# A change to a kernel

A Trainium2 kernel in raw Bass. Each change is traced through the code before it is run; then its result is given, and at the end why.

## The inputs

From the reference program:

~~~python
kernel_name = 'mk_conv_seq_d1_conv_nchw64_c0af1e'
_drawn_inputs = setup_inputs
def setup_inputs(seed: int = 0):
    np.random.seed(seed)
    _w = jnp.asarray
    def _rec_inputs():
        import jax
        import jax.numpy as jnp
        _gk = jax.random.key(seed)
        x = -0.000125 + 0.9999 * jax.random.normal(jax.random.fold_in(_gk, 1), (2, 64, 512, 512), jnp.float32)
        return x
    x = _rec_inputs()
    def _L0_conv_setup():
        import jax, jax.numpy as jnp
        import numpy as np
        from jax import lax
        _REC_LO = np.array([0.23037781330885523, 0.7148465705525415, 0.6308807679295904, -0.02798376941698385, -0.18703481171888114, 0.030841381835986965, 0.032883011666982945, -0.010597401784997278], dtype=np.float32)
        _DEC_LO = _REC_LO[::-1].copy()
        _DEC_HI = (_REC_LO * np.array([-1.0, 1.0] * 4, dtype=np.float32)).copy()
        _FLEN = 8
        _K = 0.1
        _LN_EPS = 1e-05
        def _dwt_last(x):
            pad = [(0, 0)] * (x.ndim - 1) + [(_FLEN - 1, _FLEN - 1)]
            xe = jnp.pad(x, pad, mode='symmetric')[..., 1:]
            L = xe.shape[-1]
            lhs = xe.reshape(-1, 1, L)
            rhs = jnp.stack([jnp.asarray(_DEC_LO[::-1]), jnp.asarray(_DEC_HI[::-1])])[:, None, :]
            y = lax.conv_general_dilated(lhs, rhs, window_strides=(2,), padding='VALID')
            y = y.reshape(x.shape[:-1] + (2, y.shape[-1]))
            return (y[..., 0, :], y[..., 1, :])
        def _dwt_axis(x, axis):
            x = jnp.swapaxes(x, axis, -1)
            a, d = _dwt_last(x)
            return (jnp.swapaxes(a, axis, -1), jnp.swapaxes(d, axis, -1))
        key = jax.random.key(seed)
        k1, k2, k3 = jax.random.split(key, 3)
        B, C, H, W = (2, 64, 512, 512)
        x = jax.random.normal(k1, (B, C, H, W), dtype=jnp.float32)
        conv_w = jax.random.normal(k2, (C, C), dtype=jnp.float32) * (1.0 / np.sqrt(C))
        conv_b = jax.random.normal(k3, (C,), dtype=jnp.float32) * 0.01
        ln_w = jnp.ones((C,), dtype=jnp.float32)
        ln_b = jnp.zeros((C,), dtype=jnp.float32)
        return {'x': x, 'conv_w': conv_w, 'conv_b': conv_b, 'ln_w': ln_w, 'ln_b': ln_b}
    _L0_conv_all = _L0_conv_setup()
    _L0_conv_in = {k: v for k, v in _L0_conv_all.items() if k in ('conv_w', 'conv_b', 'ln_w', 'ln_b', )}
    del _L0_conv_all
    return {
        "x": x,
        "L0_conv_conv_w": _L0_conv_in["conv_w"],
        "L0_conv_conv_b": _L0_conv_in["conv_b"],
        "L0_conv_ln_w": _L0_conv_in["ln_w"],
        "L0_conv_ln_b": _L0_conv_in["ln_b"],
    }
def setup_inputs(seed=0):
    import zlib
    import numpy as np
    out = dict(_drawn_inputs(seed))
    spreads = {'L0_conv_ln_w': (1.0, 0.2), 'L0_conv_ln_b': (0.0, 0.1)}
    factors = {'L0_conv_conv_b': 5.937}
    for name, (base, spread) in spreads.items():
        noise = np.random.default_rng([zlib.crc32(name.encode()), seed]).standard_normal(out[name].shape)
        drawn = base * np.exp(spread * noise) if base else spread * noise
        out[name] = jnp.asarray(drawn.astype(out[name].dtype))
    for name, factor in factors.items():
        out[name] = (out[name] * factor).astype(out[name].dtype)
    return out
~~~

## The kernel

This version passes the check below.

~~~python
from contextlib import ExitStack
import concourse.bass as bass
from concourse import mybir
import numpy as np
F32 = mybir.dt.float32
F32R = mybir.dt.float32r
ALU = mybir.AluOpType
ACT = mybir.ActivationFunctionType
AX = mybir.AxisListType
B, C, H, W = 2, 64, 512, 512
P = 128
NIMG = B * C
TAPS = 8
L = (H + TAPS - 1) // 2
NB = H // P
BW = P // 2 + 3
HALF = P + 3
LAP = 2 * HALF - L
K_GATE = 0.1
LN_EPS = 1e-5
GATE_ONE = 1.0 + 1e-8 / K_GATE ** 2
MB = 88
MSTART = [0, MB, 2 * HALF - MB]
MPAD = L + 2
SEG = [(0, 172), (172, 170), (342, 170)]
SEGLOW = [0, 86, L - MB]
PAIRS = L + 1
RG = 4
TPS = B * RG
STEPS = PAIRS // RG
TRIPS = STEPS // 2
WCOLS = 2 * RG
VB = 4
LOW = P // VB // 2
M_LAG = 3
Z_LAG = 5
LAG = TPS + 6
def filter_bands():
    lo = np.array([0.23037781330885523, 0.7148465705525415, 0.6308807679295904, -0.02798376941698385,
                   -0.18703481171888114, 0.030841381835986965, 0.032883011666982945,
                   -0.010597401784997278], dtype=np.float32)
    hi = (lo * np.array([-1.0, 1.0] * 4, dtype=np.float32))[::-1]
    full = np.zeros((2, L, H), np.float32)
    for f, taps in enumerate((lo, hi)):
        for n in range(L):
            for k in range(TAPS):
                i = 2 * n - (TAPS - 2) + k
                i = -1 - i if i < 0 else 2 * H - 1 - i if i >= H else i
                full[f, n, i] += taps[k]
    bands = np.zeros((P, NB, 2, BW), np.float32)
    for q in range(NB):
        bands[:, q] = full[:, q * BW - 3 * q:q * BW - 3 * q + BW, q * P:(q + 1) * P].transpose(2, 0, 1)
    return bands
def lerp(n):
    s = (n + 0.5) * L / H - 0.5
    i = int(np.floor(s))
    f = s - i
    return i, (0.0 if i < 0 else 1.0 if i + 1 >= L else 1.0 - f), (1.0 if i < 0 else 0.0 if i + 1 >= L else f)
def column_upsampler():
    up = np.zeros((MB, W), np.float32)
    for (w0, n), low in zip(SEG, SEGLOW):
        for w in range(w0, w0 + n):
            i, a, b = lerp(w)
            for k, v in ((i, a), (i + 1, b)):
                if v:
                    up[k - low, w] = v
    return up
def first_row(pair):
    return (8097 * pair - 2000) // 4096
def row_weights():
    f = np.zeros((2, C, PAIRS, 2), np.float32)
    seen = np.zeros(H, int)
    for pair in range(PAIRS):
        for g in range(2):
            h = tile_row(pair) + g
            i, a, b = lerp(h)
            if i + 1 == pair:
                seen[h] += 1
                f[0, :, pair, g], f[1, :, pair, g] = -a, -b
    assert (seen == 1).all()
    return f.reshape(P, 2 * PAIRS)
def tile_row(pair):
    return 0 if pair == 0 else H - 2 if pair == PAIRS - 1 else first_row(pair)
def selectors():
    p = np.arange(P)
    mean = np.zeros((P, TPS // VB, P // VB), np.float32)
    spread = np.zeros((P, TPS, P), np.float32)
    for v in range(TPS // VB):
        for at in (0, LOW):
            mean[p, v, at + 2 * v + p // C] = 1.0 / C
    for t in range(TPS):
        for at in (0, LOW):
            spread[at + P // VB * (t % VB) + 2 * (t // VB) + p // C, t, p] = 1.0
    minus_low = -(p % (P // VB) >= LOW).astype(np.float32)[:, None]
    return mean, spread, minus_low
def build(nc, x, conv_wt, conv_b, ln_w, ln_b, c_bands, c_up, c_rows, c_mean, c_spread, c_low, out):
    m_dram = nc.dram_tensor("m_scratch", (NIMG, MPAD, L), F32, kind="Internal").ap()
    x_img = x.rearrange("b c (q p) w -> (b c) p q w", p=P)
    x_rows_of = x.rearrange("b c h w -> b h c w")
    out_rows_of = out.rearrange("b c h w -> b h c w")
    with ExitStack() as ctx:
        def sb(name, shape, dt=F32):
            return ctx.enter_context(nc.sbuf_tensor(name, shape, dt))
        def sem(name):
            return ctx.enter_context(nc.semaphore(name))
        bands = sb("bands", [P, NB, 2, BW])
        up_in = sb("up_in", [MB, W])
        up_w = sb("up_w", [MB, W], F32R)
        rows_f = sb("rows_f", [P, 2 * PAIRS])
        mean_sel = sb("mean_sel", [P, TPS // VB, P // VB])
        spread_sel = sb("spread_sel", [P, TPS, P], F32R)
        minus_low = sb("minus_low", [P, 1])
        gate_one = sb("gate_one", [P, 1])
        ln_eps = sb("ln_eps", [P, 1])
        zero_row = sb("zero_row", [P, L])
        w_t = sb("w_t", [P, C])
        w_sum = sb("w_sum", [P, 1])
        w_cent = sb("w_cent", [P, C])
        b_rows = sb("b_rows", [P, C])
        b_sum = sb("b_sum", [P, 1])
        b_col = sb("b_col", [P, 1])
        b_cent = sb("b_cent", [P, 1])
        lnw_col = sb("lnw_col", [P, 1])
        lnb_col = sb("lnb_col", [P, 1])
        rec = sb("rec", [MB, 2, 3, L])
        resid = sb("resid", [MB, 3, L])
        scaled = sb("scaled", [MB, 3, L])
        x_rows = sb("x_rows", [P, 2, B, RG // 2, 2, W])
        m_out = sb("m_out", [MB, 2, 3, L])
        m_rows = sb("m_rows", [P, 2, B, RG, L])
        w_rows = sb("w_rows", [P, 2, WCOLS, C])
        q_hi = sb("q_hi", [MB, 2, 3, P], F32R)
        q_lo = sb("q_lo", [MB, 2, 3, P], F32R)
        y_sq = sb("y_sq", [P, 2 * VB, W])
        y = sb("y", [P, 2, TPS, W])
        z = sb("z", [P, 2, TPS, W])
        def part(tensor, rows, at, shape):
            dims = [chr(ord("a") + i) for i in range(len(tensor.shape) - 1)]
            flat = tensor[:].rearrange(f"p {' '.join(dims)} -> p ({' '.join(dims)})")
            n = int(np.prod(shape))
            to = [chr(ord("a") + i) for i in range(len(shape))]
            ap = flat[0:rows, at:at + n].rearrange(f"p ({' '.join(to)}) -> p {' '.join(to)}",
                                                   **dict(zip(to[:-1], shape[:-1])))
            return ap, at + n
        x_in, _ = part(y, P, 0, (2, NB, W))
        hfilt, _ = part(x_rows, P, 2 * TPS * W - 2 * NB * 2 * 2 * HALF, (2, NB, 2, 2 * HALF))
        spread_in, _ = part(x_rows, P, 0, (TPS, P))
        sq, _ = part(y_sq, MB, 0, (3, 2, L))
        uv, at = part(z, MB, 0, (2, 3, 2, L))
        det, at = part(z, MB, at, (2, 3, L))
        energy, at = part(z, MB, at, (3, L))
        logd, _ = part(z, MB, at, (3, L))
        var = sb("var", [P, W])
        lvar = sb("lvar", [P, W])
        r_try = sb("r_try", [P, W])
        vr = sb("vr", [P, W])
        vrr = sb("vrr", [P, W])
        rstd = sb("rstd", [P, W])
        r_hi = sb("r_hi", [P, W], F32R)
        r_parts = sb("r_parts", [P, 2, W], F32R)
        banks = ctx.enter_context(nc.psum_tensor("banks", [P, 8, 512], F32))
        bands_in = sem("bands_in")
        const_in = sem("const_in")
        cleared = sem("cleared")
        pads_out = sem("pads_out")
        dve_chain = sem("dve_chain")
        ready = sem("ready")
        x_landed = [sem(f"x_landed{i}") for i in range(2)]
        m_stored = [sem(f"m_stored{i}") for i in range(2)]
        h_done = sem("h_done")
        h_act = sem("h_act")
        h_dve = sem("h_dve")
        folded = sem("folded")
        w_done = sem("w_done")
        uv_done = sem("uv_done")
        sq_done = sem("sq_done")
        det_done = sem("det_done")
        energy_done = sem("energy_done")
        log_done = sem("log_done")
        rec_done = sem("rec_done")
        resid_done = sem("resid_done")
        scaled_done = sem("scaled_done")
        m_done = sem("m_done")
        xr_landed = [[sem(f"xr_landed{i}{b}") for b in range(B)] for i in range(2)]
        mr_landed = [[sem(f"mr_landed{i}{b}") for b in range(B)] for i in range(2)]
        z_stored = [sem(f"z_stored{b}") for b in range(B)]
        wr_done = sem("wr_done")
        q_done = sem("q_done")
        qhi_done = sem("qhi_done")
        q_copied = sem("q_copied")
        y_done = sem("y_done")
        ysq_done = sem("ysq_done")
        y_copied = sem("y_copied")
        v_done = sem("v_done")
        var_done = sem("var_done")
        lvar_done = sem("lvar_done")
        rtry_done = sem("rtry_done")
        vr_done = sem("vr_done")
        vrr_done = sem("vrr_done")
        rstd_done = sem("rstd_done")
        rhi_done = sem("rhi_done")
        r_done = sem("r_done")
        bc_done = sem("bc_done")
        norm_done = sem("norm_done")
        relu_done = [sem(f"relu_done{b}") for b in range(B)]
        NCONST = 10
        WREADY = 1
        block = ctx.enter_context(nc.Block())
        def h_bank(col_block):
            pair = banks[:, 2 * (col_block % 2):2 * (col_block % 2) + 2, 0:2 * HALF]
            return pair.rearrange("p h (f n) -> p h f n", f=2)
        def w_bank(row_block):
            return banks[0:MB, 4 + 2 * (row_block % 2):6 + 2 * (row_block % 2), 0:L]
        def q_bank(t):
            return banks[0:MB, t % 2, 0:3 * P].rearrange("p (s m) -> p s m", s=3)
        def y_bank(t):
            return banks[:, 2 + t % 4, :]
        v_bank = banks[:, 6, :]
        def z_tile(k):
            return z[:, k // TPS % 2, k % TPS, :]
        bc_bank = banks[:, 7, :]
        @block.sync
        def _(sp):
            def load_image(i, u):
                sp.dma_start(x_in[:, u], x_img[i]).then_inc(x_landed[u], 16)
            sp.dma_start(bands[:], c_bands).then_inc(bands_in, 16)
            load_image(0, 0)
            for dst, src in ((up_in[:], c_up), (rows_f[:], c_rows),
                             (mean_sel[:], c_mean), (spread_in, c_spread), (minus_low[:], c_low)):
                sp.dma_start(dst, src).then_inc(const_in, 16)
            sp.dma_start(w_t[:], bass.AP(conv_wt.tensor, 0, [[0, 2], [C, C], [1, C]])).then_inc(const_in, 16)
            for col, src in ((b_col, conv_b), (lnw_col, ln_w), (lnb_col, ln_b)):
                sp.dma_start(col[:], bass.AP(src.tensor, 0, [[0, 2], [1, C], [1, 1]])).then_inc(const_in, 16)
            sp.dma_start(b_rows[:], bass.AP(conv_b.tensor, 0, [[0, P], [1, C]])).then_inc(const_in, 16)
            sp.wait_ge(cleared, 1)
            sp.dma_start(m_dram[:, 0, :], zero_row[:]).then_inc(pads_out, 16)
            sp.dma_start(m_dram[:, MPAD - 1, :], zero_row[:]).then_inc(pads_out, 16)
            load_image(1, 1)
            def store_m(i2, u):
                sp.wait_ge(m_done, 2 * i2 + u + 1)
                for k, at, rows, n in ((0, 0, MB, 0), (1, 0, P - MB, MB),
                                       (1, HALF - MB, L - MB - P, P), (2, 0, MB, L - MB)):
                    sp.dma_start(m_dram[2 * i2 + u, 1 + n:1 + n + rows, :],
                                 m_out[at:at + rows, u, k, :]).then_inc(m_stored[u], 16)
            def images(p, store=True):
                for u in range(2):
                    sp.wait_ge(h_done, 8 * p + NB * u - NB)
                    load_image(2 * p + u, u)
                    if store:
                        store_m(p - M_LAG, u)
            for p in range(1, M_LAG):
                images(p, store=False)
            with sp.Fori(M_LAG, NIMG // 2) as p:
                images(p)
            def load_x(step, u, t):
                b, r = t // RG, t % RG
                pair = RG * step + r
                low = tile_row(pair) if isinstance(step, int) else first_row(pair)
                if not (isinstance(step, int) and step < 2):
                    sp.wait_ge(y_done, TPS * step - 2 * TPS + t + 1)
                sp.dma_start(x_rows[r % 2 * C:(r % 2 + 1) * C, u, b, r // 2],
                             x[b, :, bass.ds(low, 2), :]).then_inc(xr_landed[u][b], 16)
            def load_m(step, u, b):
                if not (isinstance(step, int) and step < 2):
                    sp.wait_ge(q_done, TPS * step - 2 * TPS + RG * b + RG)
                for s in range(2):
                    src = m_dram[b * C:(b + 1) * C, bass.ds(RG * step + s, RG), :]
                    sp.dma_start(m_rows[s * C:(s + 1) * C, u, b], src).then_inc(mr_landed[u][b], 16)
            for t in range(RG):
                load_x(0, 0, t)
            sp.wait_ge(pads_out, 32)
            for u in range(2):
                sp.wait_ge(m_stored[u], 4 * 16 * (C // 2))
            for u in range(2):
                load_m(u, u, 0)
            for i2 in range(NIMG // 2 - M_LAG, NIMG // 2 - 1):
                for u in range(2):
                    store_m(i2, u)
            sp.wait_ge(w_done, 3 * (NIMG - 1))
            for t in range(RG, TPS):
                load_x(0, 0, t)
            sp.wait_ge(w_done, 3 * NIMG)
            for t in range(TPS):
                load_x(1, 1, t)
            for u in range(2):
                store_m(NIMG // 2 - 1, u)
            for u in range(2):
                sp.wait_ge(m_stored[u], 4 * 16 * (NIMG // 2))
            for u in range(2):
                load_m(u, u, 1)
            def step(n, u):
                for t in range(TPS):
                    if t % RG == 0:
                        load_m(n, u, t // RG)
                    load_x(n, u, t)
            for n in range(2, 6):
                step(n, n % 2)
            with sp.Fori(3, TRIPS) as p:
                for u in range(2):
                    step(2 * p + u, u)
            step(STEPS - 1, 0)
        @block.gpsimd
        def _(pool):
            def store_z(step, u, j):
                b, r = j % B, j // B
                t = RG * b + r
                pool.wait_ge(relu_done[b], 16 * RG * step + 16 * (r + 1))
                if not (isinstance(step, int) and step == 0 and r == 0):
                    pool.wait_ge(z_stored[b], 32 * RG * step + 32 * r)
                low, halves = first_row(RG * step + r), (0, 1)
                if isinstance(step, int):
                    low = tile_row(RG * step + r)
                    if RG * step + r == PAIRS - 1:
                        halves = (1,)
                for g in halves:
                    pool.dma_start(out[b, :, bass.ds(low + g, 1), :].rearrange("c h w -> c (h w)"),
                                   z[g * C:(g + 1) * C, u, t, :]).then_inc(z_stored[b], 32 // len(halves))
            def step(n, u):
                for j in range(TPS):
                    store_z(n, u, j)
            step(0, 0)
            step(1, 1)
            with pool.Fori(1, TRIPS) as p:
                for u in range(2):
                    step(2 * p + u, u)
            step(STEPS - 1, 0)
            for b in range(B):
                pool.wait_ge(z_stored[b], 32 * PAIRS)
        @block.tensor
        def _(pe):
            def h_filters(i2, u, first=False):
                pe.wait_ge(x_landed[u], 16 * i2 + 16)
                for q in range(NB):
                    if not (first and q < 2):
                        done = 8 * i2 + NB * u + q - 1
                        pe.wait_ge(h_act, done)
                        pe.wait_ge(h_dve, done)
                    o = h_bank(q)
                    for k in range(NB):
                        n = 64 * (k % 2)
                        last = nc.tensor.matmul(o[:, k // 2, :, n:n + BW], x_in[:, u, k, q * P:(q + 1) * P],
                                                bands[:, k], start=(k % 2 == 0), stop=(k % 2 == 1),
                                                skip_group_check=True)
                    last.then_inc(h_done, 1)
            def w_filters(i2, u, first=False):
                pe.wait_ge(folded, 2 * i2 + u + 1)
                for k in range(3):
                    if not (first and k < 2):
                        done = 6 * i2 + 3 * u + k - 1
                        pe.wait_ge(uv_done, done)
                    o = w_bank(3 * u + k)
                    for f in range(2):
                        for q in range(NB):
                            last = nc.tensor.matmul(o[:, f, 64 * q:64 * q + BW],
                                                    hfilt[:, u, q, 1 - f, MSTART[k]:MSTART[k] + MB],
                                                    bands[:, q, f, :], start=(q == 0), stop=(q == NB - 1),
                                                    skip_group_check=True)
                    last.then_inc(w_done, 1)
            pe.wait_ge(bands_in, 16)
            h_filters(0, 0, first=True)
            h_filters(0, 1)
            w_filters(0, 0, first=True)
            h_filters(1, 0)
            w_filters(0, 1)
            with pe.Fori(1, NIMG // 2 - 1) as p:
                h_filters(p, 1)
                w_filters(p, 0)
                h_filters(p + 1, 0)
                w_filters(p, 1)
            h_filters(NIMG // 2 - 1, 1)
            w_filters(NIMG // 2 - 1, 0)
            w_filters(NIMG // 2 - 1, 1)
            def conv_m(p, k):
                p, k = p + k // (2 * TPS), k % (2 * TPS)
                u, b, r = k // TPS, k % TPS // RG, k % RG
                if r == 0:
                    pe.wait_ge(mr_landed[u][b], 2 * 16 * p + 2 * 16)
                if k % TPS == 0:
                    pe.wait_ge(wr_done, 2 * p + u + 1)
                if not (isinstance(p, int) and p == 0 and k < 2):
                    pe.wait_ge(q_copied, 2 * TPS * p + k - 1)
                for s in range(3):
                    last = nc.tensor.matmul(q_bank(k)[:, s, :], m_rows[:, u, b, r, SEGLOW[s]:SEGLOW[s] + MB],
                                            w_rows[:, u, 2 * r:2 * r + 2, :].rearrange("p g c -> p (g c)"),
                                            start=True, stop=True)
                last.then_inc(q_done, 1)
            def conv_x_ready(p, k):
                u, b, r = k // TPS, k % TPS // RG, k % RG
                if r == 0:
                    pe.wait_ge(xr_landed[u][b], 16 * RG * p + 16 * RG)
                if not (isinstance(p, int) and p == 0 and k < 4):
                    pe.wait_ge(y_copied, 2 * TPS * p + k - 2)
            def conv_x(k):
                u, b, r = k // TPS, k % TPS // RG, k % RG
                for g in range(2):
                    for t in range(2):
                        rows = slice(t * C, (t + 1) * C)
                        nc.tensor.matmul(y_bank(k + t)[g * C:(g + 1) * C, :], w_cent[rows, :],
                                         x_rows[rows, u, b, r // 2, g, :],
                                         start=True, stop=False, skip_group_check=True)
            def up(p, k):
                o = y_bank(k)
                pe.wait_ge(q_copied, 2 * TPS * p + k + 1)
                for s, (w0, n) in enumerate(SEG):
                    for part in (q_hi, q_lo):
                        last = nc.tensor.matmul(o[:, w0:w0 + n], part[:, k % 2, s, :], up_w[:, w0:w0 + n],
                                                start=False, stop=(s == 2 and part is q_lo), skip_group_check=True)
                last.then_inc(y_done, 1)
            def variances(p, k):
                u, v = (k % (2 * TPS)) // TPS, k % TPS // VB
                pe.wait_ge(ysq_done, 2 * TPS * p + k + VB)
                if v == 0 and not (isinstance(p, int) and p == 0 and k < TPS):
                    pe.wait_ge(var_done, 2 * p + k // TPS)
                for t in range(VB):
                    rows = slice(P // VB * t, P // VB * (t + 1))
                    last = nc.tensor.matmul(v_bank[rows, :], mean_sel[:, v, :], y_sq[:, (k + t) % (2 * VB), :],
                                            start=(v == 0), stop=(v == TPS // VB - 1))
                last.then_inc(v_done, 1)
            def spread(p, k, first=False):
                u, t = (k % (2 * TPS)) // TPS, k % TPS
                if t == 0:
                    pe.wait_ge(r_done, 2 * p + k // TPS + 1)
                if not (first and k < 1):
                    pe.wait_ge(norm_done, 2 * TPS * p + k)
                nc.tensor.matmul(bc_bank, spread_sel[:, t, :], r_parts[:, u, :],
                                 start=True, stop=True).then_inc(bc_done, 1)
            def trip(p, first=False, last=False):
                tiles = TPS if last else 2 * TPS
                for k in range(tiles):
                    if k % VB == 2 and not (first and k == 2):
                        variances(p, k - 2 - VB)
                    if k % 2 == 0:
                        conv_x_ready(p, k)
                    if not (last and k == tiles - 1):
                        conv_m(p, k + 1)
                    if k % 2 == 0:
                        conv_x(k)
                    if not (first and k < LAG):
                        spread(p, k - LAG, first)
                    up(p, k)
            pe.wait_ge(ready, WREADY)
            for bank_user in (h_act, h_dve):
                pe.wait_ge(bank_user, NB * NIMG)
            pe.wait_ge(uv_done, 3 * NIMG)
            conv_m(0, 0)
            trip(0, first=True)
            with pe.Fori(1, TRIPS) as p:
                trip(p)
            trip(TRIPS, last=True)
            variances(TRIPS, TPS - VB)
            for k in range(TPS - LAG, TPS):
                spread(TRIPS, k)
        @block.scalar
        def _(act):
            nc.scalar.preload_act_table_set("natural_log_exp_and_others")
            act.wait_ge(cleared, 1)
            def copy_h(i2, u, q):
                act.wait_ge(h_done, 8 * i2 + NB * u + q + 1)
                if q == 0 and not (isinstance(i2, int) and i2 == 0):
                    act.wait_ge(w_done, 6 * i2 + 3 * u - 3)
                nc.scalar.copy(hfilt[:, u, q, :, 0:HALF], h_bank(q)[:, 0]).then_inc(h_act, 1)
            def copy_uv(i2, u, k):
                act.wait_ge(w_done, 6 * i2 + 3 * u + k + 1)
                if k == 0 and not (isinstance(i2, int) and i2 == 0):
                    act.wait_ge(det_done, 2 * i2 + u - 1)
                    act.wait_ge(sq_done, 2 * i2 + u - 1)
                nc.scalar.copy(uv[:, u, k], w_bank(3 * u + k)).then_inc(uv_done, 1)
            def squares(i2, u):
                act.wait_ge(uv_done, 6 * i2 + 3 * u + 3)
                if not (isinstance(i2, int) and i2 == 0 and u == 0):
                    act.wait_ge(energy_done, 2 * i2 + u)
                nc.scalar.activation(sq, uv[:, u], ACT.Square, scale=1.0 / K_GATE).then_inc(sq_done, 1)
            def log(i2, u):
                act.wait_ge(energy_done, 2 * i2 + u + 1)
                if not (isinstance(i2, int) and i2 == 0 and u == 0):
                    act.wait_ge(rec_done, 2 * i2 + u)
                nc.scalar.activation(logd, energy, ACT.Ln, bias=gate_one[0:MB, :]).then_inc(log_done, 1)
            def exp(i2, u):
                act.wait_ge(log_done, 2 * i2 + u + 1)
                if not (isinstance(i2, int) and i2 == 0):
                    act.wait_ge(m_done, 2 * i2 + u - 1)
                nc.scalar.activation(rec[:, u], logd, ACT.Exp, scale=-1.0).then_inc(rec_done, 1)
            def step(i2, u, before=True, after=True):
                n2, b2, v = i2 + u, i2 - 1 + u, 1 - u
                for q in range(NB):
                    if after:
                        copy_h(n2, v, q)
                    if before and q == 1:
                        squares(b2, v)
                for k in range(3):
                    copy_uv(i2, u, k)
                    if before and k == 0:
                        log(b2, v)
                    if before and k == 1:
                        exp(b2, v)
            for q in range(NB):
                copy_h(0, 0, q)
            step(0, 0, before=False)
            step(0, 1)
            step(1, 0)
            step(1, 1)
            with act.Fori(2, NIMG // 2 - 1) as p:
                step(p, 0)
                step(p, 1)
            step(NIMG // 2 - 1, 0)
            step(NIMG // 2 - 1, 1, after=False)
            squares(NIMG // 2 - 1, 1)
            log(NIMG // 2 - 1, 1)
            exp(NIMG // 2 - 1, 1)
            def copy_q(p, k):
                act.wait_ge(q_done, 2 * TPS * p + k + 1)
                if not (isinstance(p, int) and p == 0 and k < 2):
                    act.wait_ge(y_done, 2 * TPS * p + k - 1)
                nc.scalar.copy(q_hi[:, k % 2], q_bank(k)).then_inc(qhi_done, 1)
            def square_y(p, k):
                act.wait_ge(y_copied, 2 * TPS * p + k + 1)
                if k % VB == 0 and not (isinstance(p, int) and p == 0 and k < 2 * VB):
                    act.wait_ge(v_done, 2 * TPS // VB * p + k // VB - 1)
                nc.scalar.activation(y_sq[:, k % (2 * VB), :], y[:, k // TPS, k % TPS, :], ACT.Square
                                     ).then_inc(ysq_done, 1)
            def first_rsqrt(n, u, first):
                act.wait_ge(v_done, TPS // VB * n + TPS // VB)
                if not first:
                    act.wait_ge(rstd_done, n)
                nc.scalar.activation(lvar[:], v_bank, ACT.Ln, bias=ln_eps[:]).then_inc(lvar_done, 1)
                act.wait_ge(lvar_done, n + 1)
                nc.scalar.activation(r_try[:], lvar[:], ACT.Exp, scale=-0.5).then_inc(rtry_done, 1)
            def relu(p, k):
                act.wait_ge(norm_done, 2 * TPS * p + k + 1)
                zt = z_tile(k)
                nc.scalar.activation(zt, zt, ACT.Relu, scale=lnw_col[:], bias=lnb_col[:]
                                 ).then_inc(relu_done[k % TPS // RG], 16)
            def trip(p, first=False, last=False):
                tiles = TPS if last else 2 * TPS
                for k in range(tiles):
                    if not (last and k == tiles - 1):
                        copy_q(p, k + 1)
                    if k % TPS == 2 and not (first and k == 2):
                        first_rsqrt(2 * p + k // TPS - 1, 1 - k // TPS, first)
                    if k >= 1:
                        square_y(p, k - 1)
                    elif not first:
                        square_y(p - 1, 2 * TPS - 1)
                    if k >= LAG:
                        relu(p, k - LAG)
                    elif not first:
                        relu(p - 1, k - LAG + 2 * TPS)
            act.wait_ge(ready, WREADY)
            copy_q(0, 0)
            trip(0, first=True)
            with act.Fori(1, TRIPS) as p:
                trip(p)
            trip(TRIPS, last=True)
            square_y(TRIPS, TPS - 1)
            first_rsqrt(STEPS - 1, 0, False)
            for k in range(TPS - LAG, TPS):
                relu(TRIPS, k)
        @block.vector
        def _(dve):
            nc.vector.memset(gate_one[:], GATE_ONE)
            nc.vector.memset(ln_eps[:], LN_EPS)
            nc.vector.memset(zero_row[:], 0.0).then_inc(cleared, 1)
            def copy_h(i2, u, q):
                dve.wait_ge(h_done, 8 * i2 + NB * u + q + 1)
                if q == 0 and not (isinstance(i2, int) and i2 == 0):
                    dve.wait_ge(w_done, 6 * i2 + 3 * u - 3)
                nc.vector.tensor_copy(hfilt[:, u, q, :, HALF:2 * HALF], h_bank(q)[:, 1]).then_inc(h_dve, 1)
            def fold(i2, u):
                dve.wait_ge(h_act, 8 * i2 + NB * u + NB)
                dve.wait_ge(h_dve, 8 * i2 + NB * u + NB)
                both = hfilt[:, u, :, :, HALF:HALF + LAP]
                nc.vector.tensor_tensor(both, both, hfilt[:, u, :, :, HALF - LAP:HALF], ALU.add).then_inc(folded, 1)
            def detail(i2, u):
                dve.wait_ge(uv_done, 6 * i2 + 3 * u + 3)
                if not (isinstance(i2, int) and i2 == 0):
                    dve.wait_ge(scaled_done, 2 * i2 + u - 1)
                nc.vector.tensor_tensor(det[:, u], uv[:, u, :, 0, :], uv[:, u, :, 1, :], ALU.add).then_inc(det_done, 1)
            def energies(i2, u):
                dve.wait_ge(sq_done, 2 * i2 + u + 1)
                if not (isinstance(i2, int) and i2 == 0 and u == 0):
                    dve.wait_ge(resid_done, 2 * i2 + u)
                nc.vector.tensor_tensor(energy, sq[:, :, 0, :], sq[:, :, 1, :], ALU.add).then_inc(energy_done, 1)
            def gate(i2, u, part):
                n = 2 * i2 + u + 1
                if part == 0:
                    dve.wait_ge(rec_done, n)
                    nc.vector.scalar_tensor_tensor(resid[:], energy, GATE_ONE, rec[:, u],
                                                   ALU.add, ALU.mult).then_inc(resid_done, 1)
                if part == 1:
                    dve.wait_ge(resid_done, n)
                    dve.wait_ge(det_done, n)
                    nc.vector.scalar_tensor_tensor(scaled[:], resid[:], -2.0, det[:, u],
                                                   ALU.add, ALU.mult).then_inc(scaled_done, 1)
                if part == 2:
                    dve.wait_ge(scaled_done, n)
                    if not (isinstance(i2, int) and i2 == 0):
                        dve.wait_ge(m_stored[u], 4 * 16 * i2)
                    nc.vector.tensor_tensor(m_out[:, u], scaled[:], rec[:, u], ALU.mult).then_inc(m_done, 1)
            def step(i2, u, before=True, after=True):
                n2, b2, v = i2 + u, i2 - 1 + u, 1 - u
                two_before = not (isinstance(i2, int) and i2 == 0)
                for q in range(NB):
                    if after:
                        copy_h(n2, v, q)
                    if two_before and q == 1:
                        gate(i2 - 1, u, 0)
                    if before and q == 2:
                        energies(b2, v)
                if after:
                    fold(n2, v)
                if before:
                    detail(b2, v)
                if two_before:
                    gate(i2 - 1, u, 1)
                    gate(i2 - 1, u, 2)
            for q in range(NB):
                copy_h(0, 0, q)
            fold(0, 0)
            dve.wait_ge(const_in, 16 * NCONST)
            nc.vector.tensor_copy(spread_sel[:], spread_in)
            nc.vector.tensor_copy(up_w[:], up_in[:])
            nc.vector.reduce_sum(w_sum[:], w_t[:], AX.X)
            nc.vector.reduce_sum(b_sum[:], b_rows[:], AX.X).then_inc(dve_chain, 1)
            dve.wait_ge(dve_chain, 1)
            nc.vector.scalar_tensor_tensor(w_cent[:], w_sum[:].to_broadcast([P, C]), -1.0 / C, w_t[:],
                                           ALU.mult, ALU.add)
            nc.vector.scalar_tensor_tensor(b_cent[:], b_sum[:], -1.0 / C, b_col[:], ALU.mult, ALU.add
                                           ).then_inc(ready, 1)
            step(0, 0, before=False)
            step(0, 1)
            step(1, 0)
            step(1, 1)
            with dve.Fori(2, NIMG // 2 - 1) as p:
                step(p, 0)
                step(p, 1)
            step(NIMG // 2 - 1, 0)
            step(NIMG // 2 - 1, 1, after=False)
            for part in range(3):
                gate(NIMG // 2 - 1, 0, part)
            energies(NIMG // 2 - 1, 1)
            detail(NIMG // 2 - 1, 1)
            for part in range(3):
                gate(NIMG // 2 - 1, 1, part)
            def row_weights_of(p, u, first=False):
                if not first:
                    dve.wait_ge(q_done, 2 * TPS * p + TPS * u - TPS)
                f = rows_f[:, bass.ds((2 * p + u) * WCOLS, WCOLS)]
                nc.vector.tensor_tensor(w_rows[:, u], f.unsqueeze(2).to_broadcast([P, WCOLS, C]),
                                        w_cent[:].unsqueeze(1).to_broadcast([P, WCOLS, C]),
                                        ALU.mult).then_inc(wr_done, 1)
            def copy_y(p, k):
                dve.wait_ge(y_done, 2 * TPS * p + k + 1)
                if k % TPS == 0 and not (isinstance(p, int) and p == 0):
                    dve.wait_ge(ysq_done, 2 * TPS * p + k - TPS)
                nc.vector.tensor_scalar(y[:, k // TPS, k % TPS, :], y_bank(k), b_cent[:], None,
                                        ALU.add).then_inc(y_copied, 1)
            def split_q(p, k):
                dve.wait_ge(qhi_done, 2 * TPS * p + k + 1)
                if not (isinstance(p, int) and p == 0 and k < 2):
                    dve.wait_ge(y_done, 2 * TPS * p + k - 1)
                nc.vector.tensor_tensor(q_lo[:, k % 2], q_bank(k), q_hi[:, k % 2].bitcast(F32),
                                        ALU.subtract).then_inc(q_copied, 1)
            def read_variance(n, u, first):
                dve.wait_ge(lvar_done, n + 1)
                if not first:
                    dve.wait_ge(vr_done, n)
                nc.vector.tensor_scalar(var[:], v_bank, LN_EPS, None, ALU.add).then_inc(var_done, 1)
            def newton(n, part):
                if part == 0:
                    dve.wait_ge(rtry_done, n + 1)
                    dve.wait_ge(var_done, n + 1)
                    nc.vector.tensor_tensor(vr[:], var[:], r_try[:], ALU.mult).then_inc(vr_done, 1)
                if part == 1:
                    dve.wait_ge(vr_done, n + 1)
                    nc.vector.scalar_tensor_tensor(vrr[:], vr[:], -0.5, r_try[:],
                                                   ALU.mult, ALU.mult).then_inc(vrr_done, 1)
                if part == 2:
                    dve.wait_ge(vrr_done, n + 1)
                    nc.vector.scalar_tensor_tensor(rstd[:], vrr[:], 1.5, r_try[:],
                                                   ALU.add, ALU.mult).then_inc(rstd_done, 1)
            def split_r(n, u, part):
                if part == 0:
                    dve.wait_ge(rstd_done, n + 1)
                    if not (isinstance(n, int) and n == 0):
                        dve.wait_ge(r_done, n)
                    nc.vector.tensor_copy(r_hi[:], rstd[:]).then_inc(rhi_done, 1)
                if part == 1:
                    dve.wait_ge(rhi_done, n + 1)
                    if not (isinstance(n, int) and n < 2):
                        dve.wait_ge(bc_done, TPS * (n - 1))
                    nc.vector.scalar_tensor_tensor(r_parts[:, u, :], r_hi[:].bitcast(F32), minus_low[:], rstd[:],
                                                   ALU.mult, ALU.add).then_inc(r_done, 1)
            def normalise(p, k):
                k2, step = k % (2 * TPS), 2 * p + k // TPS
                dve.wait_ge(bc_done, 2 * TPS * p + k + 1)
                if not (isinstance(step, int) and step < 2):
                    dve.wait_ge(z_stored[k2 % TPS // RG], 32 * RG * step + 32 * (k2 % RG + 1) - 32 * 2 * RG)
                nc.vector.tensor_tensor(z_tile(k), bc_bank, y[:, k2 // TPS, k2 % TPS, :], ALU.mult).then_inc(norm_done, 1)
            def trip(p, first=False, last=False):
                tiles = TPS if last else 2 * TPS
                for k in range(tiles):
                    u, at = k // TPS, k % TPS
                    n = 2 * p + u - 1
                    stats = not (first and k < TPS)
                    if not (last and k == tiles - 1):
                        split_q(p, k + 1)
                    if stats and at == 2:
                        read_variance(n, 1 - u, first)
                    if stats and at == 4:
                        split_r(n, 1 - u, 0)
                    if k >= LAG:
                        normalise(p, k - LAG)
                    elif not first:
                        normalise(p - 1, k - LAG + 2 * TPS)
                    if stats and at == 2:
                        newton(n, 0)
                        newton(n, 1)
                    if stats and at == 3:
                        newton(n, 2)
                    if stats and at == 4:
                        split_r(n, 1 - u, 1)
                    if at == 1 and not last:
                        row_weights_of(p + u, 1 - u, first and u == 0)
                    copy_y(p, k)
            row_weights_of(0, 0, first=True)
            split_q(0, 0)
            trip(0, first=True)
            trip(1)
            with dve.Fori(2, TRIPS) as p:
                trip(p)
            trip(TRIPS, last=True)
            read_variance(STEPS - 1, 0, False)
            for part in range(3):
                newton(STEPS - 1, part)
            for part in range(2):
                split_r(STEPS - 1, 0, part)
            for k in range(TPS - LAG, TPS):
                normalise(TRIPS, k)
_INS = ['x', 'L0_conv_conv_w', 'L0_conv_conv_b', 'L0_conv_ln_w', 'L0_conv_ln_b']
_OUTS = [((B, C, H, W), 'float32')]
def kernel(**inputs):
    import numpy as _np
    import concourse.bacc as _bacc
    from concourse import mybir as _mybir
    from concourse.bass_utils import run_bass_kernel_spmd as _run
    nc = _bacc.Bacc("TRN2", target_bir_lowering=False, num_devices=1)
    arrays, args = {}, []
    given = [(name, inputs[name]) for name in _INS]
    given[1] = ("conv_w_transposed", _np.asarray(given[1][1]).T)
    mean, spread, minus_low = selectors()
    given += [("bands", filter_bands()), ("up", column_upsampler()), ("rows", row_weights()),
              ("mean", mean), ("spread", spread), ("minus_low", minus_low)]
    for name, a in given:
        a = _np.ascontiguousarray(a)
        arrays[f"in_{name}_dram"] = a
        args.append(nc.dram_tensor(f"in_{name}_dram", a.shape, _mybir.dt.from_np(a.dtype), kind="ExternalInput").ap())
    for i, (shape, dtype) in enumerate(_OUTS):
        dt = _mybir.dt.from_np(_np.dtype(dtype))
        args.append(nc.dram_tensor(f"out_{i}_dram", shape, dt, kind="ExternalOutput").ap())
    build(nc, *args)
    r = _run(nc, [arrays], core_ids=[0])
    got = tuple(r.results[0][f"out_{i}_dram"] for i in range(len(_OUTS)))
    return got[0]
~~~

## The check

Each version is built for the chip and then run in the instruction-level simulator with its race detector on. The run must end, and the outputs must be finite and agree with the reference within bounds. A version can fail by a data race, a semaphore race, a deadlock, NaN or inf, wrong values, a read of memory that it has not written, or a refusal by the build. The simulator fills memory that was never written with NaN and refuses most reads of bytes that still belong to an earlier tile.

## Change 1, to the kernel above

~~~diff
--- before.py
+++ after.py
@@ -183,7 +183,7 @@
         m_done = sem("m_done")
         xr_landed = [[sem(f"xr_landed{i}{b}") for b in range(B)] for i in range(2)]
         mr_landed = [[sem(f"mr_landed{i}{b}") for b in range(B)] for i in range(2)]
-        z_stored = [sem(f"z_stored{b}") for b in range(B)]
+        z_stored = [[sem(f"z_stored{g}{b}") for b in range(B)] for g in range(2)]
         wr_done = sem("wr_done")
         q_done = sem("q_done")
         qhi_done = sem("qhi_done")
@@ -301,20 +301,19 @@
             step(STEPS - 1, 0)
         @block.gpsimd
         def _(pool):
+            def store_row(g, pair, b, u, t):
+                low = tile_row(pair) if isinstance(pair, int) else first_row(pair)
+                pool.dma_start(out[b, :, bass.ds(low + g, 1), :].rearrange("c h w -> c (h w)"),
+                               z[g * C:(g + 1) * C, u, t, :]).then_inc(z_stored[g][b], 16)
             def store_z(step, u, j):
                 b, r = j % B, j // B
-                t = RG * b + r
-                pool.wait_ge(relu_done[b], 16 * RG * step + 16 * (r + 1))
-                if not (isinstance(step, int) and step == 0 and r == 0):
-                    pool.wait_ge(z_stored[b], 32 * RG * step + 32 * r)
-                low, halves = first_row(RG * step + r), (0, 1)
-                if isinstance(step, int):
-                    low = tile_row(RG * step + r)
-                    if RG * step + r == PAIRS - 1:
-                        halves = (1,)
-                for g in halves:
-                    pool.dma_start(out[b, :, bass.ds(low + g, 1), :].rearrange("c h w -> c (h w)"),
-                                   z[g * C:(g + 1) * C, u, t, :]).then_inc(z_stored[b], 32 // len(halves))
+                t, pair = RG * b + r, RG * step + r
+                pool.wait_ge(relu_done[b], 16 * pair + 16)
+                store_row(1, pair, b, u, t)
+                if not (isinstance(pair, int) and pair == 0):
+                    if not (isinstance(pair, int) and pair == 1):
+                        pool.wait_ge(z_stored[1][b], 16 * pair - 16)
+                    store_row(0, pair - 1, b, u if r else 1 - u, t - 1 if r else t + RG - 1)
             def step(n, u):
                 for j in range(TPS):
                     store_z(n, u, j)
@@ -325,7 +324,8 @@
                     step(2 * p + u, u)
             step(STEPS - 1, 0)
             for b in range(B):
-                pool.wait_ge(z_stored[b], 32 * PAIRS)
+                pool.wait_ge(z_stored[0][b], 16 * (PAIRS - 1))
+                pool.wait_ge(z_stored[1][b], 16 * PAIRS)
         @block.tensor
         def _(pe):
             def h_filters(i2, u, first=False):
@@ -694,7 +694,8 @@
                 k2, step = k % (2 * TPS), 2 * p + k // TPS
                 dve.wait_ge(bc_done, 2 * TPS * p + k + 1)
                 if not (isinstance(step, int) and step < 2):
-                    dve.wait_ge(z_stored[k2 % TPS // RG], 32 * RG * step + 32 * (k2 % RG + 1) - 32 * 2 * RG)
+                    for stored in z_stored:
+                        dve.wait_ge(stored[k2 % TPS // RG], 16 * RG * step + 16 * (k2 % RG + 1) - 16 * 2 * RG)
                 nc.vector.tensor_tensor(z_tile(k), bc_bank, y[:, k2 // TPS, k2 % TPS, :], ALU.mult).then_inc(norm_done, 1)
             def trip(p, first=False, last=False):
                 tiles = TPS if last else 2 * TPS
~~~

### Trace

1. Hunks in order.
   - Semaphores: `z_stored[b]` becomes `z_stored[g][b]`, four instead of two, one per row half g and batch b.
   - Pool `store_row` and `store_z`: each row's DMA raises `z_stored[g][b]` by 16. Tile `pair` now stores its half 1 at once and half 0 of `pair - 1` afterwards. The old wait for every earlier store is gone. The new wait is `pool.wait_ge(z_stored[1][b], 16 * pair - 16)`, placed between the two stores. Touched: `z`, `out`, `relu_done[b]`.
   - Pool end: the totals are `16 * (PAIRS - 1)` for half 0 and `16 * PAIRS` for half 1.
   - Vector `normalise`: one wait on each half's semaphore before overwriting a `z` slot.

2. Constants. L = 519 // 2 = 259, PAIRS = 260, RG = 4, STEPS = 65, TRIPS = 32, TPS = 8, LAG = 14. Pool runs steps 0 and 1 with Python integers, steps 2 to 63 in the `Fori`, and step 64 with integers. Four semaphores in place of two is a small growth against the 256 on the core that the Trainium skill gives (its overview), of which some are reserved, as the kernel declares well under a hundred.

3. Does half 0 read the right `z` slot? At pair 1, r = 1: `u if r` keeps u = 0, and `t - 1` is 4b. At pair 4, r = 0, u = 0 in step 1's numbering is u = 1, so `1 - u` = 0 and `t + RG - 1` = 4b + 3, which is pair 3's tile. At step 2 (p = 1, u = 0), pair 8 reads u = 1, slot 4b + 3, pair 7's tile. The slots are right. The producer of `pair - 1` is covered too: Pool waited for `relu_done[b]` at 16 * (pair - 1) + 16 on its previous visit to this b.

4. Are all rows stored, with the right addresses? `first_row` gives 1 for pair 1 (6097 // 4096), 3 for pair 2 and 5 for pair 3. Pair 0 uses `tile_row` = 0, so its half 0 is row 0 and its half 1 is row 1. At the end, pair 258 gives 2087026 // 4096 = 509, so rows 509 and 510. Pair 259 starts at 510 by `tile_row`, and half 1 stores row 511. Half 0 of pair 259 is never stored, as before with `halves = (1,)`. Half 0 therefore has 259 stores and half 1 has 260 per batch, which match the two final waits. No access is out of bounds.

5. Does the order of writes to `out` matter? Row 1 is half 1 of pair 0 and half 0 of pair 1. For row 1, `lerp(1)` has s = 1.5 * 259 / 512 - 0.5 = 0.259, so i = 0 and i + 1 = 1: the owner is pair 1. `row_weights` gives pair 0's half 1 no weight for that row, so its data there is wrong. Pair 1's half 0 must land after pair 0's half 1. In general such overlaps occur whenever `first_row` advances by 1, roughly every 43 pairs, and half 0 of `pair - 1` then overlaps half 1 of `pair - 2`.

6. Does the new wait give that order? Counts for one b, on Pool's queue:
   - pair 0: half 1 of 0 issued. No wait.
   - pair 1: half 1 of 1 issued. No wait, since `pair == 1` is excluded. Half 0 of 0 issued.
   - pair 2: half 1 of 2 issued. Then wait `z_stored[1][b] >= 16`, then half 0 of 1 issued (row 1).
   When the wait at pair 2 runs, three DMAs with 16 each have been issued on this semaphore: pairs 0, 1 and 2, in total 48. The wait asks for 16. It is meant for pair 0, but nothing in the code requires pair 0 to be the one that supplies the 16.

7. Could queue order close that? All three are issued from Pool. The Trainium skill's DMA page says that two DMAs through the same engine are not ordered in their writes, that the semaphore counts up to 16 engines finishing independently, and that two DMAs in flight sharing one semaphore can satisfy a threshold before the earlier one has landed. So 16 may be met by pair 1's increments, or by a mixture. Queue order is no substitute.

8. Do the `relu_done` waits close it by delaying pair 1 or pair 2 until pair 0 has landed? They order the stores after the ScalarE writes only. `relu` raises `relu_done[b]` per tile without waiting for any store. `normalise` skips its store waits for `step < 2`. Nothing there waits for `z_stored` in steps 0 and 1. It does not close.

9. A middle pair, say 100: on the previous visit Pool waited for 16 * 98, and now half 1 of pair 100 has been issued, so 16 * 101 are issued and 16 * 99 is asked. Increments of pairs 98, 99 and 100 can all contribute. The earlier form waited for `32 * RG * step + 32 * r` before issuing anything further, so the threshold equalled everything issued and was exact. That exactness is what the removed wait supplied.

10. The Vector waits. At step 2, k2 = 0, `normalise` asks 16 on each of `z_stored[0][0]` and `z_stored[1][0]`, meaning pair 0's stores, so that slot u = 0, t = 0 may be overwritten. By then Pool may have issued pairs 1 and 2 onward on the same semaphores. Half 0 has no wait on its own semaphore at all until the end, so several of its stores may be outstanding. These thresholds can also be met by other increments, leaving the read of `z` unordered with the overwrite.

11. Could Pool and Vector deadlock? The slot of pair 4(n - 2) + 3 is released by half 0 issued when pair 4(n - 1) is relued, one step earlier than step n's tile. Its relu depends only on earlier Vector work. The thresholds never exceed what is issued by then. No cycle.

12. Is each operand legal? The stores keep the old shapes: 64 partitions of `z`, one row of `out`, issued from Pool. Offsets `low + g` come from the same `first_row` expression, with pair - 1 symbolic from pair 8 on. No refusal is visible.

13. Weighing. The slots, rows, totals and dependencies across engines are right. The fault is that one semaphore has up to three in-flight stores while waits ask for fewer than issued, first at Pool's pair 2 with threshold 16 out of 48. That ambiguity is present on every schedule, while the resulting overlap on row 1 of `out` and the reuse of `z` follow from it, and whether they give wrong data depends on timing. The forecast is a semaphore race, with a data race on `out` as the next candidate; a checker that took one queue's completions as ordered would let it pass.

Verdict before the run: it fails with a semaphore race (chance of passing: 22 in 100).

### Result

The version failed with a semaphore race.

~~~text
SemaphoreRace: Pool (I-594) waits for semaphore $134 z_stored10 >= 16, which can be met by Pool (I-582) (incremented it to 16) and also by Pool (I-592) (incremented it to 48): on hardware the wait may pass after either.
~~~

## Trying a fix

Step 6 found this: I-582 fits pair 0's half 1, raising `z_stored10` to 16, and I-592 pair 2's, reaching 48, beside the wait for 16. Step 10 gives half 0's same slip. Each semaphore needs its previous store awaited before its next is issued.

~~~diff
--- before.py
+++ after.py
@@ -310,8 +310,10 @@
                 t, pair = RG * b + r, RG * step + r
                 pool.wait_ge(relu_done[b], 16 * pair + 16)
+                if not (isinstance(pair, int) and pair == 0):
+                    pool.wait_ge(z_stored[1][b], 16 * pair)
                 store_row(1, pair, b, u, t)
                 if not (isinstance(pair, int) and pair == 0):
                     if not (isinstance(pair, int) and pair == 1):
-                        pool.wait_ge(z_stored[1][b], 16 * pair - 16)
+                        pool.wait_ge(z_stored[0][b], 16 * pair - 16)
                     store_row(0, pair - 1, b, u if r else 1 - u, t - 1 if r else t + RG - 1)
             def step(n, u):
~~~

Before each store, Pool now waits for exactly what its semaphore has been promised, so increments beyond a Vector threshold follow the counted ones. Half 1 of `pair - 2` has landed before half 0 of `pair - 1` is issued, which orders the shared rows of `out`. Every awaited store is already issued, so no cycle appears. The added symbolic wait in the `Fori` is a small build risk; a pass is likely. Chance of passing: 92 in 100.

The patched version passed the check.

The pass shows that the pair of waits satisfies the check; no run tested either alone, and the patched version was not run on a chip. By the code the patch cures the fault. It gives up overlap between half-1 stores of one batch: row order needs only `pair - 2` landed, but `pair - 1` is awaited too. Half 0 stays deferred on its own semaphore. Splitting the semaphores by parity could keep two half-1 stores in flight.

## Why change 1 failed

The deciding rule comes from the message, and the Trainium skill's DMA page agrees: up to 16 engines finish independently, so a threshold shared by DMAs in flight can be met before the earlier one lands. Before the change, the wait for `32 * RG * step + 32 * r` covered everything issued on `z_stored[b]`.

On a chip the output can be wrong: pair 0's half 1 and pair 1's half 0 both write row 1, and a late pair 0 store would leave the unweighted row there. This was not run on a chip.

The trace in hindsight. Step 6 decided it, and step 7 rightly refused queue order as cover.

Step 10 overstates: "Half 0 has no wait on its own semaphore at all until the end". That holds on Pool only; `normalise` waits on both halves from step 2, with 16 at k2 = 0. The doubt about Vector's thresholds was not reported by the failing run, which stopped at Pool's wait. The patched version does not have it: pair 1's store on each half's semaphore is issued only after Pool has waited for 16 there, so its increments follow the ones that Vector counts.

Step 13 says that the "dependencies across engines are right", which does not hold for change 1: as step 10 found, Vector's waits for 16 can be met by stores of later pairs while pair 0's store is still reading its `z` slot. Step 12 calls `pair - 1` symbolic from pair 8 on, but step 64 runs with integers, so for pairs 256 to 259 it is an integer again. That does not touch the cause.

Row 509 for pair 258, overlaps about every 43 pairs and 101 stores issued at pair 100 recount correctly.

To carry over. When a change lets a queue issue a further DMA before waiting for an earlier one on the same semaphore, compare each threshold, on every engine that waits there, with all the increments that may have been issued on it by then. An increment that the wait does not count is safe when it is ordered after the wait, or after the increments that the wait counts. If it is ordered after neither, wait for the total of all increments issued by then, or wait for the counted increments before issuing the further DMA, or give each in-flight DMA its own semaphore and drain that before reuse.
